# A change to a kernel

A Trainium2 kernel in raw Bass. Each change is traced through the code before it is run; then its result is given, and at the end why.

## The inputs

From the reference program:

~~~python
kernel_name = 'mk_vit_tower_cls_d1_tok_img768_r4_37ea9d'
~~~

The reference program's inputs, by name, type and shape:

~~~text
x: float32 [8, 3, 128, 128]
cls_tok: float32 [1, 1, 192]
L0_tok_patch_w: float32 [192, 3, 16, 16]
L0_tok_patch_b: float32 [192]
L0_tok_ln_g: float32 [192]
L0_tok_ln_b: float32 [192]
L0_tok_qkv_w: float32 [192, 576]
L0_tok_qkv_b: float32 [576]
L0_tok_proj_w: float32 [192, 192]
L0_tok_proj_b: float32 [192]
L0_tok_ff1_w: float32 [192, 768]
L0_tok_ff1_b: float32 [768]
L0_tok_ff2_w: float32 [768, 192]
L0_tok_ff2_b: float32 [192]
L0_attn_qkv_w: float32 [576, 192]
L0_attn_proj_w: float32 [192, 192]
L0_attn_proj_b: float32 [192]
L0_attn_rand_matrix: float32 [12, 16, 32]
L0_ffn_norm1_w: float32 [192]
L0_ffn_norm1_b: float32 [192]
L0_ffn_qkv_w: float32 [576, 192]
L0_ffn_qkv_b: float32 [576]
L0_ffn_proj_w: float32 [192, 192]
L0_ffn_proj_b: float32 [192]
L0_ffn_norm2_w: float32 [192]
L0_ffn_norm2_b: float32 [192]
L0_ffn_w_gate: float32 [192, 8]
L0_ffn_W1: float32 [8, 192, 768]
L0_ffn_b1: float32 [8, 768]
L0_ffn_W2: float32 [8, 768, 192]
L0_ffn_b2: float32 [8, 192]
~~~

## The kernel

This version passes the check below. Parts that the changes do not touch are left out, as marked.

~~~python
from contextlib import ExitStack
import numpy as np
import concourse.bass as bass
from concourse import mybir
F32 = mybir.dt.float32
F32R = mybir.dt.float32r
ALU = mybir.AluOpType
ACT = mybir.ActivationFunctionType
AXX = mybir.AxisListType.X
IMAGES = 8
PATCHES = 64
TOKENS = PATCHES + 1
D = 192
CH = 96
KC = D // CH
HEADS = 12
HD = D // HEADS
PAD = 32
HPC = 128 // PAD
HC = HEADS // HPC
HIDDEN = 768
FC = HIDDEN // 128
EXPERTS = 8
GROUPS = 2
GI = IMAGES // GROUPS
ALL = IMAGES * TOKENS
NG = GI * TOKENS
GATE_ROWS = 104
GATE_TILES = ALL // GATE_ROWS
EPS = 1e-5
DENOM_EPS = 1e-12
FEATURES = 2 * HD
SCALE = float(HD) ** -0.5
# ... lines 34 to 38 left out
def build_tower(nc, dram, out):
    ctx = ExitStack()
    with ctx:
        def sem(name):
            return ctx.enter_context(nc.semaphore(name))
        cursor = [-(-nc.sbuf_base // 64) * 64]
        def reserve(nbytes):
            at = cursor[0]
            cursor[0] += -(-nbytes // 64) * 64
            return at
        def place(name, shape, at, dt=F32):
            return nc.alloc_sbuf_tensor_at(name, shape, dt, offset=at)
        def own(name, shape, dt=F32):
            return place(name, shape, reserve(4 * int(np.prod(shape[1:]))), dt)
# ... lines 53 to 64 left out
        def vec(name, c=None):
            i = 2 * COLS96.index(name)
            return cols96[:, i:i + KC] if c is None else cols96[:, i + c:i + c + 1]
        def col(name, j):
            i = 0
            for n, w in COLS128:
                if n == name:
                    return cols128[:, i + j:i + j + 1]
                i += w
# ... lines 74 to 77 left out
        at_xc = reserve(4 * KC * ALL)
# ... lines 79 to 91 left out
        def tok_place(name, shape):
            t = place(name, shape, tok_off[0])
            tok_off[0] += 4 * int(np.prod(shape[1:]))
            return t
# ... lines 96 to 120 left out
        hg = place("hg", [128, FC, ALL], at_u)
        hh = place("hh", [128, FC, ALL], at_u + 4 * FC * ALL, F32R)
        hl = place("hl", [128, FC, ALL], at_u + 4 * 2 * FC * ALL, F32R)
# ... lines 124 to 132 left out
        w1f = own("w1f", [CH, KC, HIDDEN])
        w2f = own("w2f", [128, FC, D])
        n1, n2 = 4 * KC * HIDDEN, 4 * FC * D
        at_s = [reserve(2 * n1 + 2 * n2), at_s1]
        w1h = [place(f"w1h{s}", [CH, KC, HIDDEN], at_s[s], F32R) for s in range(2)]
        w1l = [place(f"w1l{s}", [CH, KC, HIDDEN], at_s[s] + n1, F32R) for s in range(2)]
        w2h = [place(f"w2h{s}", [128, FC, D], at_s[s] + 2 * n1, F32R) for s in range(2)]
        w2l = [place(f"w2l{s}", [128, FC, D], at_s[s] + 2 * n1 + n2, F32R) for s in range(2)]
        gate_b = [own(f"gate_b{s}", [128, ALL]) for s in range(2)]
        gh = place("gh", [128, ALL], at_xc)
        gates_T = place("gates_T", [EXPERTS, ALL], at_sq)
        outbuf = z
        xh = own("xh", [CH, KC, ALL], F32R)
        xl = own("xl", [CH, KC, ALL], F32R)
        logit = own("logit", [GATE_ROWS, GATE_TILES, EXPERTS])
        cmp_gt = own("cmp_gt", [GATE_ROWS, GATE_TILES, EXPERTS, EXPERTS])
        cmp_eq = own("cmp_eq", [GATE_ROWS, GATE_TILES, EXPERTS, EXPERTS])
        rank = own("rank", [GATE_ROWS, GATE_TILES * EXPERTS])
        gsum = own("gsum", [GATE_ROWS, GATE_TILES])
        gates = own("gates", [GATE_ROWS, GATE_TILES, EXPERTS])
        ps = ctx.enter_context(nc.psum_tensor("ps", [128, 8, 512], F32))
        gates_dram = nc.dram_tensor("gates_by_expert", [EXPERTS, ALL], F32, kind="Internal").ap()
        PS = FC // 2
# ... lines 156 to 169 left out
        consts_set = sem("consts_set")
# ... lines 171 to 225 left out
        perf_rden = sem("perf_rden")
        perf_odone = sem("perf_odone")
        xh_ready = sem("xh_ready")
        xl_ready = sem("xl_ready")
        gl_ready = sem("gl_ready")
        gchain = sem("gchain")
        gexp = sem("gexp")
        gt_ready = sem("gt_ready")
        gt_taken = sem("gt_taken")
        g_stored = sem("g_stored")
        g_loaded = [sem(f"g_loaded{s}") for s in range(2)]
        w1_loaded = sem("w1_loaded")
        w2_loaded = sem("w2_loaded")
        w1_hi = sem("w1_hi")
        w1_lo = sem("w1_lo")
        w2_hi = sem("w2_hi")
        w2_lo = sem("w2_lo")
        e1_ready = sem("e1_ready")
        e1_gelu = sem("e1_gelu")
        gated = sem("gated")
        h_hi = sem("h_hi")
        h_lo = sem("h_lo")
        hidden_read = sem("hidden_read")
        y_ready = sem("y_ready")
        base_ready = sem("base_ready")
# ... lines 251 to 253 left out
        def cols(g, tokens):
            return slice(g * GI * tokens, (g + 1) * GI * tokens)
        MEAN, VAR, PT0, VB, OB = (4, 5), (6, 7), 3, 5, 6
        KLB, PVB, KVB, POB = 0, 1, 2, 3
        @block.sync
        def _(sp):
            for i in range(PS):
                k = slice(2 * i, 2 * i + 2)
                sp.dma_start(patch_w[:, k], dram["patch_w"][:, k]).then_inc(loaded[f"patch_w{i}"], 16)
                sp.dma_start(patches[:, k], dram["patches"][:, k]).then_inc(loaded[f"patches{i}"], 16)
            for name, dst in loads:
                sp.dma_start(dst[:], dram[name]).then_inc(loaded[name], 16)
                if name == "tok_wo":
                    sp.dma_start(w1f[:], dram["w1"][0]).then_inc(w1_loaded, 16)
                    sp.dma_start(w2f[:], dram["w2"][0]).then_inc(w2_loaded, 16)
            sp.wait_ge(gt_taken, 2)
            sp.dma_start(gates_dram, gates_T[:]).then_inc(g_stored, 16)
            sp.wait_ge(g_stored, 16)
            sp.dma_start(gate_b[0][:], gates_dram[0:1, :].partition_broadcast(128)).then_inc(g_loaded[0], 16)
            def next_expert(u, s, row):
                sp.wait_ge(w1_lo, u)
                sp.dma_start(w1f[:], row(dram["w1"])).then_inc(w1_loaded, 16)
                sp.wait_ge(w2_lo, u)
                sp.dma_start(w2f[:], row(dram["w2"])).then_inc(w2_loaded, 16)
            def next_gates(u, s):
                sp.dma_start(gate_b[s][:], gates_dram[bass.ds(u, 1), :].partition_broadcast(128)
                             ).then_inc(g_loaded[s], 16)
            sp.dma_start(gate_b[1][:], gates_dram[1:2, :].partition_broadcast(128)).then_inc(g_loaded[1], 16)
            next_expert(1, 1, lambda w: w[1])
            with sp.Fori(0, (EXPERTS - 2) // 2) as i:
                for s in range(2):
                    u = 2 * i + (2 + s)
                    next_expert(u, s, lambda w: w[bass.ds(u, 1)].rearrange("o p k n -> (o p) k n"))
                    sp.wait_ge(gated, FC * (u - 1))
                    next_gates(u, s)
            for g in range(GROUPS):
                sp.wait_ge(out_ready, g + 1)
                sp.dma_start(out[:, :, cols(g, TOKENS)], outbuf[:, :, cols(g, TOKENS)]).then_inc(stored, 16)
            sp.wait_ge(stored, 16 * GROUPS)
        @block.gpsimd
        def _(pool):
            def copies(T, q_src, x_src, q_read, x_read, before):
                def one(b):
                    n = before + b
                    if not (isinstance(n, int) and n == 0):
                        pool.wait_ge(q_read, n)
                    nc.gpsimd.tensor_copy(q_img[:, :, 0:T], q_src[:, :, bass.ds(b * T, T)]).then_inc(q_copied, 1)
                    if not (isinstance(n, int) and n == 0):
                        pool.wait_ge(x_read, n)
                    nc.gpsimd.tensor_copy(x_img[:, :, 0:T], x_src[:, :, bass.ds(b * T, T)]).then_inc(x_copied, 1)
                one(0)
                with pool.Fori(1, IMAGES) as b:
                    one(b)
            def lo1(s, u):
                pool.wait_ge(w1_hi, u + 1)
                nc.gpsimd.tensor_tensor(w1l[s][:], w1f[:], w1h[s][:].bitcast(F32), ALU.subtract).then_inc(w1_lo, 1)
            def lo2(s, u):
                pool.wait_ge(w2_hi, u + 1)
                nc.gpsimd.tensor_tensor(w2l[s][:], w2f[:], w2h[s][:].bitcast(F32), ALU.subtract).then_inc(w2_lo, 1)
            pool.wait_ge(q_taken, GROUPS * HC)
            copies(PATCHES, qT, ffo, s_ready, v_ready, 0)
            lo1(0, 0)
            pool.wait_ge(f_done, 2 * GROUPS * HC)
            copies(TOKENS, fk, nrm, kl_ready, perf_vready, 0)
            pool.wait_ge(q_taken, 2 * GROUPS * HC)
            copies(TOKENS, qT, nrm, s_ready, v_ready, IMAGES)
            for g in range(GROUPS):
                c = cols(g, TOKENS)
                pool.wait_ge(xh_ready, g + 1)
                nc.gpsimd.tensor_tensor(xl[:, :, c], nrm[:, :, c], xh[:, :, c].bitcast(F32),
                                        ALU.subtract).then_inc(xl_ready, 1)
            def iteration(u, s, last=False):
                if not last:
                    lo1(1 - s, u + 1)
                lo2(s, u)
            iteration(0, 0)
            with pool.Fori(0, (EXPERTS - 2) // 2) as i:
                iteration(2 * i + 1, 1)
                iteration(2 * i + 2, 0)
            iteration(EXPERTS - 1, 1, last=True)
        @block.scalar
        def _(act):
# ... lines 336 to 350 left out
            def affine(ready, before, w, b, dst, done):
                for g in range(GROUPS):
                    act.wait_ge(ready, before + g + 1)
                    for c in range(KC):
                        last = nc.scalar.activation(dst[:, c, cols(g, TOKENS)], z[:, c, cols(g, TOKENS)],
                                                    ACT.Identity, scale=vec(w, c), bias=vec(b, c))
                    last.then_inc(done, 1)
            def gelus(f):
                for g in range(GROUPS):
                    for m in range(FC):
                        t = (f * GROUPS + g) * FC + m
                        act.wait_ge(ff1_ready, t + 1)
                        nc.scalar.activation(hid[:, m, cols(g, PATCHES)], ps[:, t % 4, 0:GI * PATCHES],
                                             ACT.Gelu_apprx_tanh, bias=col("tok_ff1_b", m)).then_inc(ff1_gelu, 1)
            def take_q(a, T, bias):
                for g in range(GROUPS):
                    for c in range(HC):
                        t = (a * GROUPS + g) * HC + c
                        act.wait_ge(q_ready, t + 1)
                        nc.scalar.activation(qT[:, c, cols(g, T)], ps[:, t % 2, 0:GI * T], ACT.Identity,
                                             bias=col(bias, c)).then_inc(q_taken, 1)
            def attention(a, T):
                def exp(b):
                    n = IMAGES * a + b
                    act.wait_ge(sub_done, n + 1)
                    act.wait_ge(pt_ready, n)
                    nc.scalar.activation(eprob[0:T, :, 0:T], prob[0:T, :, 0:T], ACT.Exp,
                                         scale=SCALE).then_inc(exp_done, 1)
                def take_v(b):
                    n = IMAGES * a + b
                    act.wait_ge(v_ready, n + 1)
                    nc.scalar.copy(vpad[0:T, :, 0:HD],
                                   ps[0:T, VB, 0:D].rearrange("p (h d) -> p h d", d=HD)).then_inc(v_taken, 1)
                def take_pt(b):
                    n = IMAGES * a + b
                    act.wait_ge(pt_ready, n + 1)
                    half = HEADS // 2
                    for j in range(2):
                        last = nc.scalar.copy(
                            probT[0:T, half * j:half * (j + 1), 0:T],
                            ps[0:T, PT0 + j, 0:half * T].rearrange("p (h t) -> p h t", t=T))
                    last.then_inc(pt_taken, 1)
                def reciprocal(b):
                    n = IMAGES * a + b
                    act.wait_ge(den_ready, n + 1)
                    nc.scalar.activation(lden[:, :, 0:T], den[:, :, 0:T], ACT.Ln).then_inc(den_log, 1)
                    act.wait_ge(den_log, n + 1)
                    nc.scalar.activation(rden[:, :, 0:T], lden[:, :, 0:T], ACT.Exp,
                                         scale=-1.0).then_inc(rden_ready, 1)
# ... lines 400 to 408 left out
            def exp_and_log():
                nc.scalar.preload_act_table_set("natural_log_exp_and_others")
            exp_and_log()
            act.wait_ge(loaded["cols96"], 16)
            for g in range(GROUPS):
# ... lines 414 to 418 left out
                last.then_inc(tokx_ready, 1)
            act.wait_ge(consts_set, 2)
            layernorm(0, PATCHES)
            act.wait_ge(loaded["cols128"], 16)
# ... lines 423 to 428 left out
            act.wait_ge(w1_loaded, 16)
            nc.scalar.copy(w1h[0][:], w1f[:]).then_inc(w1_hi, 1)
            layernorm(1, TOKENS)
            for g in range(GROUPS):
# ... lines 433 to 445 left out
            def take_kv(b):
                act.wait_ge(kv_ready, b + 1)
                for j in range(HPC):
                    r = slice(PAD * j, PAD * (j + 1))
                    last = nc.scalar.activation(
                        kvbd[r, :, r], ps[r, KVB, 0:HC * 128].rearrange("p (c n) -> p c n", c=HC)[:, :, r],
                        ACT.Copy, scale=1.0 / FEATURES)
                last.then_inc(kv_taken, 1)
            def key_features(b):
                act.wait_ge(kl_ready, b + 1)
                nc.scalar.activation(kfeat[:], ps[0:TOKENS, KLB, 0:HC * 128], ACT.Exp).then_inc(kf_done, 1)
                act.wait_ge(perf_vready, b + 1)
                nc.scalar.copy(vpad[:, :, 0:HD],
                               ps[0:TOKENS, PVB, 0:D].rearrange("p (h d) -> p h d", d=HD)
                               ).then_inc(perf_vtaken, 1)
# ... lines 461 to 480 left out
            def hi1(s, u):
                act.wait_ge(w1_loaded, 16 * (u + 1))
                nc.scalar.copy(w1h[s][:], w1f[:]).then_inc(w1_hi, 1)
            def hi2(s, u):
                act.wait_ge(w2_loaded, 16 * (u + 1))
                nc.scalar.copy(w2h[s][:], w2f[:]).then_inc(w2_hi, 1)
            def rounded(u, m):
                t = FC * u + m
                act.wait_ge(gated, t + 1)
                nc.scalar.copy(hh[:, m, :], gh[:]).then_inc(h_hi, 1)
            def gelu(u, m):
                t = FC * u + m
                act.wait_ge(e1_ready, t + 1)
                p = 2 * (m % 2)
                first = sum(w for _, w in COLS128[:7])
                nc.scalar.activation(hg[:, m, :].rearrange("p (g t) -> p g t", g=GROUPS), ps[:, p:p + 2, 0:NG],
                                     ACT.Gelu, bias=cols128[:, bass.ds(first + t, 1)]).then_inc(e1_gelu, 1)
            def iteration(u, s, first=False, last=False):
                for m in range(FC):
                    if not first:
                        rounded(u - 1, m)
                    gelu(u, m)
                    if m == 1 and not last:
                        hi1(1 - s, u + 1)
                    if m == 3:
                        hi2(s, u)
            iteration(0, 0, first=True)
            with act.Fori(0, (EXPERTS - 2) // 2) as i:
                iteration(2 * i + 1, 1)
                iteration(2 * i + 2, 0)
            iteration(EXPERTS - 1, 1, last=True)
            for m in range(FC):
                if m == FC - 1:
                    act.wait_ge(hidden_read, 1)
                rounded(EXPERTS - 1, m)
        @block.vector
        def _(dve):
            def layernorm(n, T, src, wait_src, dst=None):
                for g in range(GROUPS):
                    c, v = cols(g, T), GROUPS * n + g + 1
                    wait_src(g)
                    dve.wait_ge(ln_mean, v)
                    mean = ps[0:CH, MEAN[g], 0:GI * T].unsqueeze(1).to_broadcast([CH, KC, GI * T])
                    nc.vector.tensor_tensor(xc[:, :, c], src[:, :, c], mean, ALU.subtract).then_inc(ln_xc, 1)
                for g in range(GROUPS):
# ... lines 526 to 528 left out
                    r = rstd[:, c].unsqueeze(1).to_broadcast([CH, KC, GI * T])
                    nc.vector.tensor_tensor((dst or z)[:, :, c], xc[:, :, c], r, ALU.mult).then_inc(ln_z, 1)
            def take_k(a, T, bias):
                for g in range(GROUPS):
                    for c in range(HC):
                        t = (a * GROUPS + g) * HC + c
                        dve.wait_ge(k_ready, t + 1)
                        nc.vector.scalar_tensor_tensor(
                            kbd[:, c, :, cols(g, T)],
                            ps[:, 2 + t % 2, 0:GI * T].unsqueeze(1).to_broadcast([128, HPC, GI * T]),
                            col(bias, c),
                            headmask[:].unsqueeze(2).to_broadcast([128, HPC, GI * T]),
                            ALU.add, ALU.mult).then_inc(k_taken, 1)
            shuffle = [HD + i % HD for i in range(PAD)]
            def attention(a, T):
                first = IMAGES * a
                def centre(n):
                    dve.wait_ge(s_ready, n + 1)
                    sc = ps[0:T, 0:HC, 0:HPC * T].rearrange("p c (h t) -> p c h t", t=T)
                    nc.vector.tensor_reduce(rowmax[0:T, :].rearrange("p (c h) -> p c h", c=HC), sc,
                                            AXX, ALU.max).then_inc(max_ready, 1)
                    dve.wait_ge(max_ready, n + 1)
                    dve.wait_ge(exp_done, n)
                    m = rowmax[0:T, :].rearrange("p (c h) -> p c h", c=HC).unsqueeze(3).to_broadcast(
                        [T, HC, HPC, T])
                    nc.vector.tensor_tensor(
                        prob[0:T, :, 0:T].rearrange("p (c h) t -> p c h t", c=HC), sc, m,
                        ALU.subtract).then_inc(sub_done, 1)
                def normalise(n1):
                    dve.wait_ge(consts_set, 3)
                    dve.wait_ge(o_ready, n1)
                    o = ps[:, OB, 0:HC * T].rearrange("p (c t) -> p c t", t=T)
                    nc.vector.stream_shuffle(den[:, :, 0:T], o, shuffle).then_inc(den_ready, 1)
                    dve.wait_ge(rden_ready, n1)
                    nc.vector.tensor_tensor(oT[:, :, bass.ds((n1 - first - 1) * T, T)], o, rden[:, :, 0:T],
                                            ALU.mult).then_inc(o_done, 1)
                centre(first)
                centre(first + 1)
                with dve.Fori(first + 1, first + IMAGES - 1) as n:
                    centre(n + 1)
                    normalise(n)
                normalise(first + IMAGES - 1)
                normalise(first + IMAGES)
            def take_proj(p, T, fn):
                for g in range(GROUPS):
                    for m in range(KC):
                        dve.wait_ge(proj_ready, 4 * p + 2 * g + m + 1)
                        fn(m, cols(g, T), ps[0:CH, 4 + 2 * g + m, 0:GI * T]).then_inc(proj_taken, 1)
            def proj_bias(i, name):
                dve.wait_ge(pbe_ready, i + 1)
                nc.vector.tensor_tensor(proj_b_eff[:, i, :], ps[0:CH, 7, 0:KC], vec(name),
                                        ALU.add).then_inc(pbe_done, 1)
                dve.wait_ge(pbe_done, i + 1)
            nc.vector.memset(vpad[:], 1.0).then_inc(consts_set, 1)
            nc.vector.memset(eps_col[:], EPS).then_inc(consts_set, 1)
            nc.vector.memset(kvbd[:], 0.0).then_inc(consts_set, 1)
            dve.wait_ge(loaded["pos"], 16)
            dve.wait_ge(loaded["cols96"], 16)
            for c in range(KC):
                last = nc.vector.tensor_scalar(pos_b[:, c, :], pos[:, c, :], vec("tok_ln_b", c), None, ALU.add)
            last.then_inc(posb_ready, 1)
            layernorm(0, PATCHES, tokx, lambda g: dve.wait_ge(tokx_ready, g + 1))
            dve.wait_ge(posb_ready, 1)
            for g in range(GROUPS):
                c = cols(g, PATCHES)
# ... lines 594 to 600 left out
            def take_ff2(f, fn):
                for g in range(GROUPS):
                    for m in range(KC):
                        dve.wait_ge(ff2_ready, 4 * f + 2 * g + m + 1)
                        fn(g, m, cols(g, PATCHES), ps[0:CH, 4 + 2 * g + m, 0:GI * PATCHES]).then_inc(ff2_taken, 1)
# ... lines 606 to 614 left out
            nc.vector.tensor_copy(h_img[:, :, :, 0],
                                  vec("cls").unsqueeze(2).to_broadcast([CH, KC, IMAGES])).then_inc(cls_set, 1)
            take_ff2(1, lambda g, m, c, p: nc.vector.scalar_tensor_tensor(
                h_img[:, m, GI * g:GI * (g + 1), 1:TOKENS], p.rearrange("p (b t) -> p b t", t=PATCHES),
                vec("tok_ff2_b", m), x1[:, m, c].rearrange("p (b t) -> p b t", t=PATCHES),
                ALU.add, ALU.add))
            dve.wait_ge(cls_set, 1)
            layernorm(1, TOKENS, h, lambda g: dve.wait_ge(ff2_taken, 4 + 2 * (g + 1)), nrm)
            for g in range(GROUPS):
                for c in range(2 * HC):
                    t = 2 * HC * g + c
                    dve.wait_ge(f_lin, t + 1)
                    dst = fq if c < HC else fk
                    nc.vector.tensor_tensor(dst[:, c % HC, cols(g, TOKENS)], flin[:, t % 2, :],
                                            ps[:, t % 4, 0:NG], ALU.mult).then_inc(f_done, 1)
            with dve.Fori(1, IMAGES + 1) as n:
                dve.wait_ge(consts_set, 3)
                dve.wait_ge(perf_oready, n)
                o = ps[:, POB, 0:HC * TOKENS].rearrange("p (c t) -> p c t", t=TOKENS)
                nc.vector.stream_shuffle(den[:], o, shuffle).then_inc(perf_den, 1)
                dve.wait_ge(perf_den, n)
                nc.vector.tensor_scalar(rden[:], den[:], DENOM_EPS, None, ALU.max).then_inc(clamp_done, 1)
                dve.wait_ge(clamp_done, n)
                nc.vector.reciprocal(lden[:], rden[:]).then_inc(perf_rden, 1)
                dve.wait_ge(perf_rden, n)
                nc.vector.tensor_tensor(oT[:, :, bass.ds((n - 1) * TOKENS, TOKENS)], o, lden[:],
                                        ALU.mult).then_inc(perf_odone, 1)
            take_proj(1, TOKENS, lambda m, c, p: nc.vector.scalar_tensor_tensor(
                h[:, m, c], p, vec("perf_proj_b", m), h[:, m, c], ALU.add, ALU.add))
            layernorm(2, TOKENS, h, lambda g: dve.wait_ge(proj_taken, 4 + 2 * (g + 1)), x2)
            for g in range(GROUPS):
                c = cols(g, TOKENS)
                nc.vector.tensor_tensor(rstd2[:, c], ps[0:CH, VAR[g], 0:NG], rstd[:, c], ALU.mult
                                        ).then_inc(twice_half, 1)
                dve.wait_ge(twice_half, g + 1)
                nc.vector.tensor_tensor(rstd2[:, c], rstd2[:, c], rstd[:, c], ALU.mult).then_inc(twice_var, 1)
            for g in range(GROUPS):
                c = cols(g, TOKENS)
                dve.wait_ge(twice_rstd, g + 1)
                dve.wait_ge(ln_z, 2 * GROUPS + g + 1)
                nc.vector.tensor_tensor(z[:, :, c], x2[:, :, c],
                                        rstd2[:, c].unsqueeze(1).to_broadcast([CH, KC, NG]),
                                        ALU.mult).then_inc(twice_z, 1)
            take_k(1, TOKENS, "ffn_k_b")
            proj_bias(1, "ffn_proj_b")
            attention(1, TOKENS)
            take_proj(2, TOKENS, lambda m, c, p: nc.vector.scalar_tensor_tensor(
                xp[:, m, c], p, proj_b_eff[:, 1, m:m + 1], x2[:, m, c], ALU.add, ALU.add))
            layernorm(3, TOKENS, xp, lambda g: dve.wait_ge(proj_taken, 8 + 2 * (g + 1)))
            nc.vector.tensor_tensor(h[:], h[:], xp[:], ALU.add).then_inc(base_ready, 1)
            steps = [0]
            def step(ins):
                steps[0] += 1
                ins.then_inc(gchain, 1)
                dve.wait_ge(gchain, steps[0])
            TT, EE = GATE_TILES, EXPERTS
# ... lines 671 to 686 left out
            dve.wait_ge(gexp, 1)
            step(nc.vector.tensor_tensor(gates[:], gates[:], rank[:].rearrange("p (t e) -> p t e", e=EE), ALU.mult))
            step(nc.vector.tensor_reduce(gsum[:], gates[:], AXX, ALU.add))
            step(nc.vector.reciprocal(gsum[:], gsum[:]))
            step(nc.vector.tensor_tensor(gates[:], gates[:],
                                         gsum[:].unsqueeze(2).to_broadcast([GATE_ROWS, TT, EE]), ALU.mult))
            dve.wait_ge(gt_ready, 1)
            n = 4 * GATE_ROWS
            nc.vector.tensor_copy(gates_T[:, 0:n], ps[0:EE, 5, 0:n]).then_inc(gt_taken, 1)
            nc.vector.tensor_copy(gates_T[:, n:ALL], ps[0:EE, 6, 0:GATE_ROWS]).then_inc(gt_taken, 1)
            def iteration(u, s, turn):
                dve.wait_ge(g_loaded[s], 16 * (turn + 1))
                for m in range(FC):
                    t = FC * u + m
                    dve.wait_ge(e1_gelu, t + 1)
                    if not (isinstance(t, int) and t == 0):
                        dve.wait_ge(h_lo, t)
                    nc.vector.tensor_tensor(gh[:], hg[:, m, :], gate_b[s][:], ALU.mult).then_inc(gated, 1)
                    dve.wait_ge(h_hi, t + 1)
                    nc.vector.tensor_tensor(hl[:, m, :], gh[:], hh[:, m, :].bitcast(F32),
                                            ALU.subtract).then_inc(h_lo, 1)
            iteration(0, 0, 0)
            with dve.Fori(0, (EXPERTS - 2) // 2) as i:
                iteration(2 * i + 1, 1, i)
                iteration(2 * i + 2, 0, i + 1)
            iteration(EXPERTS - 1, 1, (EXPERTS - 2) // 2)
            dve.wait_ge(base_ready, 1)
            for g in range(GROUPS):
                for m in range(KC):
                    dve.wait_ge(y_ready, 2 * g + m + 1)
                    last = nc.vector.tensor_tensor(outbuf[:, m, cols(g, TOKENS)], h[:, m, cols(g, TOKENS)],
                                                   ps[0:CH, 4 + 2 * g + m, 0:NG], ALU.add)
                last.then_inc(out_ready, 1)
        @block.tensor
        def _(pe):
            def product(dst, pairs):
                for i, (lhsT, rhs) in enumerate(pairs):
                    last = nc.tensor.matmul(dst, lhsT, rhs, start=i == 0, stop=i == len(pairs) - 1)
                return last
            def layernorm(n, T, src, wait_src):
                for g in range(GROUPS):
                    wait_src(g)
                    product(ps[0:CH, MEAN[g], 0:GI * T],
                            [(mean_w[:], src[:, k, cols(g, T)]) for k in range(KC)]).then_inc(ln_mean, 1)
                for g in range(GROUPS):
                    pe.wait_ge(ln_sq, GROUPS * n + g + 1)
                    product(ps[0:CH, VAR[g], 0:GI * T],
                            [(mean_w[:], sq[:, k, cols(g, T)]) for k in range(KC)]).then_inc(ln_var, 1)
# ... lines 735 to 750 left out
            def queries_keys(a, blk, T, src, wait_src):
                for g in range(GROUPS):
                    wait_src(g)
                    for c in range(HC):
                        t = (a * GROUPS + g) * HC + c
                        if t >= 2:
                            pe.wait_ge(q_taken, t - 1)
                            pe.wait_ge(k_taken, t - 1)
                        for w, bank, done in ((wq, t % 2, q_ready), (wk, 2 + t % 2, k_ready)):
                            product(ps[:, bank, 0:GI * T],
                                    [(w[blk][:, k, c * 128:(c + 1) * 128], src[:, k, cols(g, T)])
                                     for k in range(KC)]).then_inc(done, 1)
            def value_bias(blk, name):
                for m in range(KC):
                    last = product(ps[0:CH, 7, m:m + 1],
                                   [(wo[blk][:, c, m * CH:(m + 1) * CH], col(name, c)) for c in range(HC)])
                last.then_inc(pbe_ready, 1)
            def values(b, k, T, blk, bank, taken, before, done):
                pe.wait_ge(x_copied, IMAGES * k + b + 1)
                if not (isinstance(b, int) and before + b == 0):
                    pe.wait_ge(taken, before + b)
                product(ps[0:T, bank, 0:D],
                        [(x_img[:, c, 0:T], wv[blk][:, c, :]) for c in range(KC)]).then_inc(done, 1)
            def attention(a, k, T, blk):
                first = IMAGES * a
                def scores(n):
                    pe.wait_ge(q_copied, n + IMAGES * (k - a) + 1)
                    if not (isinstance(n, int) and n == 0):
                        pe.wait_ge(sub_done, n)
                    for c in range(HC):
                        last = nc.tensor.matmul(
                            ps[0:T, c, 0:HPC * T].rearrange("p (h t) -> p h t", t=T),
                            q_img[:, c, 0:T], kbd[:, c, :, bass.ds((n - first) * T, T)], start=True, stop=True)
                    last.then_inc(s_ready, 1)
                def vals(n):
                    pe.wait_ge(x_copied, n + IMAGES * (k - a) + 1)
                    if not (isinstance(n, int) and n == 0):
                        pe.wait_ge(v_taken, n)
                    product(ps[0:T, VB, 0:D],
                            [(x_img[:, c, 0:T], wv[blk][:, c, :]) for c in range(KC)]).then_inc(v_ready, 1)
                def transposes(n):
                    have("ident")
                    pe.wait_ge(exp_done, n + 1)
                    if not (isinstance(n, int) and n == 0):
                        pe.wait_ge(pt_taken, n)
                    for i in range(HEADS):
                        j, o = divmod(i, HEADS // 2)
                        last = nc.tensor.transpose(ps[0:T, PT0 + j, o * T:(o + 1) * T], eprob[0:T, i, 0:T],
                                                   ident[0:T, 0:T])
                    last.then_inc(pt_ready, 1)
                def output_free(n1):
                    if not (isinstance(n1, int) and n1 == 1):
                        pe.wait_ge(o_done, n1 - 1)
                def weigh(n1):
                    pe.wait_ge(consts_set, 1)
                    pe.wait_ge(pt_taken, n1)
                    pe.wait_ge(v_taken, n1)
                    for i in range(HEADS):
                        c, j = divmod(i, HPC)
                        last = nc.tensor.matmul(ps[PAD * j:PAD * (j + 1), OB, c * T:(c + 1) * T],
                                                vpad[0:T, i, :], probT[0:T, i, 0:T], start=True, stop=True)
                    last.then_inc(o_ready, 1)
                def step(n, last=False):
                    if not last:
                        scores(n + 1)
                    output_free(n)
                    vals(n)
                    weigh(n)
                    transposes(n)
# ... lines 820 to 830 left out
            def project(blk, T, wait_src):
                for g in range(GROUPS):
                    wait_src(g)
                    for m in range(KC):
                        product(ps[0:CH, 4 + 2 * g + m, 0:GI * T],
                                [(wo[blk][:, c, m * CH:(m + 1) * CH], oT[:, c, cols(g, T)])
                                 for c in range(HC)]).then_inc(proj_ready, 1)
            def have(*names):
                for name in names:
                    pe.wait_ge(loaded[name], 16)
# ... lines 841 to 850 left out
            have("mean_w")
            layernorm(0, PATCHES, tokx, lambda g: pe.wait_ge(tokx_ready, g + 1))
            have("ff1_w", "ff2_w")
            feed_forward(0, id0, lambda g: pe.wait_ge(id0_ready, g + 1))
            have("tok_wq", "tok_wk", "tok_wv", "tok_wo", "ident", "cols128")
            queries_keys(0, "tok", PATCHES, ffo, lambda g: pe.wait_ge(ff2_taken, 2 * (g + 1)))
            value_bias("tok", "tok_v_b")
            attention(0, 0, PATCHES, "tok")
            project("tok", PATCHES, lambda g: pe.wait_ge(o_done, GI * (g + 1)))
            feed_forward(1, x1, lambda g: pe.wait_ge(proj_taken, 2 * (g + 1)))
            pe.wait_ge(cls_set, 1)
            layernorm(1, TOKENS, h, lambda g: pe.wait_ge(ff2_taken, 4 + 2 * (g + 1)))
            have("perf_wq", "perf_wk", "rand_w", "perf_wv", "perf_wo")
            for g in range(GROUPS):
# ... lines 865 to 881 left out
            def key_logits(b):
                pe.wait_ge(q_copied, IMAGES + b + 1)
                pe.wait_ge(kf_done, b)
                for c in range(HC):
                    last = nc.tensor.matmul(ps[0:TOKENS, KLB, c * 128:(c + 1) * 128], q_img[:, c, :],
                                            rand_w[:, c, :], start=True, stop=True)
                last.then_inc(kl_ready, 1)
            def perf_values(b):
                values(b, 1, TOKENS, "perf", PVB, perf_vtaken, 0, perf_vready)
            def keys_values(b):
                pe.wait_ge(kf_done, b + 1)
                pe.wait_ge(perf_vtaken, b + 1)
                for c in range(HC):
                    last = nc.tensor.matmul(ps[:, KVB, c * 128:(c + 1) * 128], kfeat[:, c * 128:(c + 1) * 128],
                                            vpad[:, c * HPC:(c + 1) * HPC, :], start=True, stop=True)
                last.then_inc(kv_ready, 1)
            def perf_out(b):
                pe.wait_ge(kv_taken, b + 1)
                if not (isinstance(b, int) and b == 0):
                    pe.wait_ge(perf_odone, b)
                for c in range(HC):
                    last = nc.tensor.matmul(ps[:, POB, c * TOKENS:(c + 1) * TOKENS], kvbd[:, c, :],
                                            qT[:, c, bass.ds(b * TOKENS, TOKENS)], start=True, stop=True)
                last.then_inc(perf_oready, 1)
# ... lines 906 to 909 left out
            def perf_step(b):
                keys_values(b)
                key_logits(b + 1)
                perf_values(b + 1)
                perf_out(b)
# ... lines 915 to 918 left out
            perf_out(IMAGES - 1)
            project("perf", TOKENS, lambda g: pe.wait_ge(perf_odone, GI * (g + 1)))
            layernorm(2, TOKENS, h, lambda g: pe.wait_ge(proj_taken, 4 + 2 * (g + 1)))
            have("ffn_wq", "ffn_wk", "ffn_wv", "ffn_wo", "w_gate", "b2")
            queries_keys(1, "ffn", TOKENS, nrm, lambda g: pe.wait_ge(aff, g + 1))
            value_bias("ffn", "ffn_v_b")
            attention(1, 2, TOKENS, "ffn")
            project("ffn", TOKENS, lambda g: pe.wait_ge(o_done, IMAGES + GI * (g + 1)))
            layernorm(3, TOKENS, xp, lambda g: pe.wait_ge(proj_taken, 8 + 2 * (g + 1)))
            pe.wait_ge(aff, 2 * GROUPS)
            for t in range(GATE_TILES):
                last = product(ps[0:GATE_ROWS, 4, t * EXPERTS:(t + 1) * EXPERTS],
                               [(nrm[:, k, t * GATE_ROWS:(t + 1) * GATE_ROWS], w_gate[:, k, :])
                                for k in range(KC)])
            last.then_inc(gl_ready, 1)
            def gates_by_expert():
                pe.wait_ge(gchain, 13)
                for t in range(GATE_TILES):
                    bank, o = (5, t * GATE_ROWS) if t < 4 else (6, 0)
                    last = nc.tensor.transpose(ps[0:EXPERTS, bank, o:o + GATE_ROWS], gates[:, t, :],
                                               ident[0:GATE_ROWS, 0:GATE_ROWS])
                last.then_inc(gt_ready, 1)
            def second_biases():
                pe.wait_ge(gt_taken, 2)
                for g in range(GROUPS):
                    for m in range(KC):
                        nc.tensor.matmul(ps[0:CH, 4 + 2 * g + m, 0:NG], b2[:, m * CH:(m + 1) * CH],
                                         gates_T[:, cols(g, TOKENS)], start=True, stop=False)
            def first_layer(u, s, m):
                t = FC * u + m
                if not (isinstance(t, int) and t < 2):
                    pe.wait_ge(e1_gelu, t - 1)
                p = 2 * (m % 2)
                w = slice(m * 128, (m + 1) * 128)
                for g in range(GROUPS):
                    c = cols(g, TOKENS)
                    last = product(ps[:, p + g, 0:NG],
                                   [pair for k in range(KC) for pair in
                                    ((w1h[s][:, k, w], xh[:, k, c]), (w1h[s][:, k, w], xl[:, k, c]),
                                     (w1l[s][:, k, w], xh[:, k, c]))])
                last.then_inc(e1_ready, 1)
            def second_layer(u, s, m, last_expert=False):
                pe.wait_ge(h_lo, FC * u + m + 1)
                for g in range(GROUPS):
                    c = cols(g, TOKENS)
                    for o in range(KC):
                        w = slice(o * CH, (o + 1) * CH)
                        dst = ps[0:CH, 4 + 2 * g + o, 0:NG]
                        end = last_expert and m == FC - 1
                        nc.tensor.matmul(dst, w2h[s][:, m, w], hh[:, m, c], start=False, stop=False)
                        nc.tensor.matmul(dst, w2h[s][:, m, w], hl[:, m, c], start=False, stop=False)
                        last = nc.tensor.matmul(dst, w2l[s][:, m, w], hh[:, m, c], start=False, stop=end)
                        if end:
                            last.then_inc(y_ready, 1)
                return last
            def iteration(u, s):
                pe.wait_ge(w1_lo, u + 1)
                for m in range(FC):
                    first_layer(u, s, m)
                    if m == 0:
                        pe.wait_ge(w2_lo, u)
                    last = second_layer(u - 1, 1 - s, m)
                return last
            pe.wait_ge(xl_ready, GROUPS)
            pe.wait_ge(w1_lo, 1)
            for m in range(FC):
                first_layer(0, 0, m)
                if m == 3:
                    gates_by_expert()
            second_biases()
            with pe.Fori(0, (EXPERTS - 2) // 2) as i:
                iteration(2 * i + 1, 1)
                iteration(2 * i + 2, 0)
            iteration(EXPERTS - 1, 1).then_inc(hidden_read, 1)
            pe.wait_ge(w2_lo, EXPERTS)
            for m in range(FC):
                second_layer(EXPERTS - 1, 1, m, last_expert=True)
def positions():
    p = np.arange(PATCHES, dtype=np.float32)[:, None]
    i = np.arange(D // 2, dtype=np.float32)[None, :]
    angle = (p / np.power(np.float32(10000.0), np.float32(2.0) * i / np.float32(D))).astype(np.float32)
    table = np.zeros((PATCHES, D), np.float32)
    table[:, 0::2] = np.sin(angle)
    table[:, 1::2] = np.cos(angle)
    return table
def layout(a):
    def rows(w, part):
        return w.reshape(-1, part, w.shape[-1]).transpose(1, 0, 2)
    def pad_cols(w, twice=False):
        out = np.zeros((D, HEADS, PAD), np.float32)
        out[:, :, :HD] = w.reshape(D, HEADS, HD)
        if twice:
            out[:, :, HD:] = w.reshape(D, HEADS, HD)
        return rows(out.reshape(D, HEADS * PAD), CH)
    def pad_rows(w):
        out = np.zeros((HEADS, PAD, D), np.float32)
        out[:, :HD] = w.reshape(HEADS, HD, D)
        return rows(out.reshape(HEADS * PAD, D), 128)
    def pad_vec(v):
        out = np.zeros((HEADS, PAD), np.float32)
        out[:, :HD] = v.reshape(HEADS, HD)
        return out.reshape(HC, 128).T
# ... lines 1021 to 1066 left out
def kernel(**inputs):
    import concourse.bacc as _bacc
    from concourse.bass_utils import run_bass_kernel_spmd as _run
    nc = _bacc.Bacc("TRN2", target_bir_lowering=False, num_devices=1)
    arrays, dram = {}, {}
    for name, v in layout({k: np.asarray(v) for k, v in inputs.items()}).items():
        arrays[f"in_{name}"] = v
        dram[name] = nc.dram_tensor(f"in_{name}", v.shape, F32, kind="ExternalInput").ap()
    out = nc.dram_tensor("out_tokens", (CH, KC, ALL), F32, kind="ExternalOutput").ap()
    build_tower(nc, dram, out)
    got = _run(nc, [arrays], core_ids=[0]).results[0]["out_tokens"]
    return np.ascontiguousarray(np.asarray(got).transpose(2, 1, 0).reshape(IMAGES, TOKENS, D))
~~~

## The check

Each version is built for the chip and then run in the instruction-level simulator with its race detector on. The run must end, and the outputs must be finite and agree with the reference within bounds. A version can fail by a data race, a semaphore race, a deadlock, NaN or inf, wrong values, a read of memory that it has not written, or a refusal by the build. The simulator fills memory that was never written with NaN and refuses most reads of bytes that still belong to an earlier tile.

## Change 1, to the kernel above

~~~diff
--- before.py
+++ after.py
@@ -139,8 +139,9 @@
         w2h = [place(f"w2h{s}", [128, FC, D], at_s[s] + 2 * n1, F32R) for s in range(2)]
         w2l = [place(f"w2l{s}", [128, FC, D], at_s[s] + 2 * n1 + n2, F32R) for s in range(2)]
         gate_b = [own(f"gate_b{s}", [128, ALL]) for s in range(2)]
-        gh = place("gh", [128, ALL], at_xc)
+        gh = [place(f"gh{j}", [128, ALL], at_xc + 4 * ALL * j) for j in range(2)]
         gates_T = place("gates_T", [EXPERTS, ALL], at_sq)
+        ones_row = own("ones_row", [1, 128])
         outbuf = z
         xh = own("xh", [CH, KC, ALL], F32R)
         xl = own("xl", [CH, KC, ALL], F32R)
@@ -232,6 +233,8 @@
         gexp = sem("gexp")
         gt_ready = sem("gt_ready")
         gt_taken = sem("gt_taken")
+        g0_ready = sem("g0_ready")
+        g0_taken = sem("g0_taken")
         g_stored = sem("g_stored")
         g_loaded = [sem(f"g_loaded{s}") for s in range(2)]
         w1_loaded = sem("w1_loaded")
@@ -266,24 +269,26 @@
                 if name == "tok_wo":
                     sp.dma_start(w1f[:], dram["w1"][0]).then_inc(w1_loaded, 16)
                     sp.dma_start(w2f[:], dram["w2"][0]).then_inc(w2_loaded, 16)
-            sp.wait_ge(gt_taken, 2)
-            sp.dma_start(gates_dram, gates_T[:]).then_inc(g_stored, 16)
-            sp.wait_ge(g_stored, 16)
-            sp.dma_start(gate_b[0][:], gates_dram[0:1, :].partition_broadcast(128)).then_inc(g_loaded[0], 16)
-            def next_expert(u, s, row):
+            def first_weights(u, row):
                 sp.wait_ge(w1_lo, u)
                 sp.dma_start(w1f[:], row(dram["w1"])).then_inc(w1_loaded, 16)
+            def second_weights(u, row):
                 sp.wait_ge(w2_lo, u)
                 sp.dma_start(w2f[:], row(dram["w2"])).then_inc(w2_loaded, 16)
             def next_gates(u, s):
                 sp.dma_start(gate_b[s][:], gates_dram[bass.ds(u, 1), :].partition_broadcast(128)
                              ).then_inc(g_loaded[s], 16)
+            first_weights(1, lambda w: w[1])
+            sp.wait_ge(gt_taken, 2)
+            sp.dma_start(gates_dram, gates_T[:]).then_inc(g_stored, 16)
+            sp.wait_ge(g_stored, 16)
             sp.dma_start(gate_b[1][:], gates_dram[1:2, :].partition_broadcast(128)).then_inc(g_loaded[1], 16)
-            next_expert(1, 1, lambda w: w[1])
+            second_weights(1, lambda w: w[1])
             with sp.Fori(0, (EXPERTS - 2) // 2) as i:
                 for s in range(2):
                     u = 2 * i + (2 + s)
-                    next_expert(u, s, lambda w: w[bass.ds(u, 1)].rearrange("o p k n -> (o p) k n"))
+                    first_weights(u, lambda w: w[bass.ds(u, 1)].rearrange("o p k n -> (o p) k n"))
+                    second_weights(u, lambda w: w[bass.ds(u, 1)].rearrange("o p k n -> (o p) k n"))
                     sp.wait_ge(gated, FC * (u - 1))
                     next_gates(u, s)
             for g in range(GROUPS):
@@ -487,7 +492,7 @@
             def rounded(u, m):
                 t = FC * u + m
                 act.wait_ge(gated, t + 1)
-                nc.scalar.copy(hh[:, m, :], gh[:]).then_inc(h_hi, 1)
+                nc.scalar.copy(hh[:, m, :], gh[m % 2][:]).then_inc(h_hi, 1)
             def gelu(u, m):
                 t = FC * u + m
                 act.wait_ge(e1_ready, t + 1)
@@ -510,8 +515,8 @@
                 iteration(2 * i + 2, 0)
             iteration(EXPERTS - 1, 1, last=True)
             for m in range(FC):
-                if m == FC - 1:
-                    act.wait_ge(hidden_read, 1)
+                if m >= FC - 2:
+                    act.wait_ge(hidden_read, EXPERTS // 2 - 1 + m - (FC - 2))
                 rounded(EXPERTS - 1, m)
         @block.vector
         def _(dve):
@@ -555,7 +560,7 @@
                         prob[0:T, :, 0:T].rearrange("p (c h) t -> p c h t", c=HC), sc, m,
                         ALU.subtract).then_inc(sub_done, 1)
                 def normalise(n1):
-                    dve.wait_ge(consts_set, 3)
+                    dve.wait_ge(consts_set, 4)
                     dve.wait_ge(o_ready, n1)
                     o = ps[:, OB, 0:HC * T].rearrange("p (c t) -> p c t", t=T)
                     nc.vector.stream_shuffle(den[:, :, 0:T], o, shuffle).then_inc(den_ready, 1)
@@ -581,6 +586,7 @@
                 dve.wait_ge(pbe_done, i + 1)
             nc.vector.memset(vpad[:], 1.0).then_inc(consts_set, 1)
             nc.vector.memset(eps_col[:], EPS).then_inc(consts_set, 1)
+            nc.vector.memset(ones_row[:], 1.0).then_inc(consts_set, 1)
             nc.vector.memset(kvbd[:], 0.0).then_inc(consts_set, 1)
             dve.wait_ge(loaded["pos"], 16)
             dve.wait_ge(loaded["cols96"], 16)
@@ -628,7 +634,7 @@
                     nc.vector.tensor_tensor(dst[:, c % HC, cols(g, TOKENS)], flin[:, t % 2, :],
                                             ps[:, t % 4, 0:NG], ALU.mult).then_inc(f_done, 1)
             with dve.Fori(1, IMAGES + 1) as n:
-                dve.wait_ge(consts_set, 3)
+                dve.wait_ge(consts_set, 4)
                 dve.wait_ge(perf_oready, n)
                 o = ps[:, POB, 0:HC * TOKENS].rearrange("p (c t) -> p c t", t=TOKENS)
                 nc.vector.stream_shuffle(den[:], o, shuffle).then_inc(perf_den, 1)
@@ -694,22 +700,32 @@
             n = 4 * GATE_ROWS
             nc.vector.tensor_copy(gates_T[:, 0:n], ps[0:EE, 5, 0:n]).then_inc(gt_taken, 1)
             nc.vector.tensor_copy(gates_T[:, n:ALL], ps[0:EE, 6, 0:GATE_ROWS]).then_inc(gt_taken, 1)
-            def iteration(u, s, turn):
-                dve.wait_ge(g_loaded[s], 16 * (turn + 1))
+            for g in range(GROUPS):
+                dve.wait_ge(g0_ready, g + 1)
+                nc.vector.tensor_copy(gate_b[0][:, cols(g, TOKENS)], ps[:, 4 + 3 * g, 0:NG]).then_inc(g0_taken, 1)
+            def gate(t, m, s):
+                dve.wait_ge(e1_gelu, t + 1)
+                nc.vector.tensor_tensor(gh[m % 2][:], hg[:, m, :], gate_b[s][:], ALU.mult).then_inc(gated, 1)
+            def iteration(u, s, turn, last=False):
                 for m in range(FC):
                     t = FC * u + m
-                    dve.wait_ge(e1_gelu, t + 1)
                     if not (isinstance(t, int) and t == 0):
                         dve.wait_ge(h_lo, t)
-                    nc.vector.tensor_tensor(gh[:], hg[:, m, :], gate_b[s][:], ALU.mult).then_inc(gated, 1)
+                    if m < FC - 1:
+                        gate(t + 1, m + 1, s)
+                    elif not last:
+                        dve.wait_ge(g_loaded[1 - s], 16 * (turn + 1))
+                        gate(t + 1, 0, 1 - s)
                     dve.wait_ge(h_hi, t + 1)
-                    nc.vector.tensor_tensor(hl[:, m, :], gh[:], hh[:, m, :].bitcast(F32),
+                    nc.vector.tensor_tensor(hl[:, m, :], gh[m % 2][:], hh[:, m, :].bitcast(F32),
                                             ALU.subtract).then_inc(h_lo, 1)
+            dve.wait_ge(g0_taken, GROUPS)
+            gate(0, 0, 0)
             iteration(0, 0, 0)
             with dve.Fori(0, (EXPERTS - 2) // 2) as i:
                 iteration(2 * i + 1, 1, i)
                 iteration(2 * i + 2, 0, i + 1)
-            iteration(EXPERTS - 1, 1, (EXPERTS - 2) // 2)
+            iteration(EXPERTS - 1, 1, 0, last=True)
             dve.wait_ge(base_ready, 1)
             for g in range(GROUPS):
                 for m in range(KC):
@@ -938,8 +954,13 @@
                     last = nc.tensor.transpose(ps[0:EXPERTS, bank, o:o + GATE_ROWS], gates[:, t, :],
                                                ident[0:GATE_ROWS, 0:GATE_ROWS])
                 last.then_inc(gt_ready, 1)
+            def first_gates():
+                pe.wait_ge(gt_taken, 2)
+                for g in range(GROUPS):
+                    nc.tensor.matmul(ps[:, 4 + 3 * g, 0:NG], ones_row[:], gates_T[0:1, cols(g, TOKENS)],
+                                     start=True, stop=True).then_inc(g0_ready, 1)
             def second_biases():
-                pe.wait_ge(gt_taken, 2)
+                pe.wait_ge(g0_taken, GROUPS)
                 for g in range(GROUPS):
                     for m in range(KC):
                         nc.tensor.matmul(ps[0:CH, 4 + 2 * g + m, 0:NG], b2[:, m * CH:(m + 1) * CH],
@@ -976,20 +997,27 @@
                 for m in range(FC):
                     first_layer(u, s, m)
                     if m == 0:
+                        if not isinstance(u, int):
+                            second_layer(u - 2, s, FC - 1)
+                        continue
+                    if m == 1:
                         pe.wait_ge(w2_lo, u)
-                    last = second_layer(u - 1, 1 - s, m)
+                        if isinstance(u, int):
+                            second_biases()
+                    last = second_layer(u - 1, 1 - s, m - 1)
                 return last
             pe.wait_ge(xl_ready, GROUPS)
             pe.wait_ge(w1_lo, 1)
             for m in range(FC):
                 first_layer(0, 0, m)
-                if m == 3:
+                if m == FC - 2:
                     gates_by_expert()
-            second_biases()
-            with pe.Fori(0, (EXPERTS - 2) // 2) as i:
-                iteration(2 * i + 1, 1)
-                iteration(2 * i + 2, 0)
-            iteration(EXPERTS - 1, 1).then_inc(hidden_read, 1)
+            first_gates()
+            iteration(1, 1)
+            with pe.Fori(1, EXPERTS // 2) as i:
+                iteration(2 * i, 0)
+                iteration(2 * i + 1, 1).then_inc(hidden_read, 1)
+            second_layer(EXPERTS - 2, 0, FC - 1).then_inc(hidden_read, 1)
             pe.wait_ge(w2_lo, EXPERTS)
             for m in range(FC):
                 second_layer(EXPERTS - 1, 1, m, last_expert=True)
~~~

### Trace

1. Hunks in order.
 - `gh` becomes two tiles at `at_xc` and `at_xc + 4*ALL`; new `ones_row` [1,128].
 - New semaphores `g0_ready`, `g0_taken`.
 - SP: `next_expert` is split. `first_weights(1)` moves before the gates wait. The load of `gate_b[0]` for expert 0 is removed.
 - ACT: `rounded` reads `gh[m % 2]`; the tail waits `hidden_read` at m=4 and m=5.
 - DVE: `consts_set` waits become 4; memset of `ones_row`; PSUM banks 4 and 7 copied to `gate_b[0]`; `gate` runs one step ahead.
 - PE: `first_gates` into banks 4 and 7; `second_biases` waits `g0_taken` and moves into iteration 1; `second_layer` lags one step more; loop range 1..3; `hidden_read` is incremented in the loop and once after it.

2. Space. `at_xc = reserve(4 * KC * ALL)` = 4160 bytes. `gh[0]` takes 0..2079 and `gh[1]` takes 2080..4159, so both fit exactly. `ones_row` adds 512 bytes; the total cannot be formed because placements are left out. `gh[1]` covers the second chunk of `xc`, last used in layernorm 3. DVE's first gate follows the gate logits, which follow the affine of that layernorm's z, so those uses are over.

3. `consts_set`. The memsets now give vpad 1, eps 2, ones 3, kvbd 4. ACT's wait for 2 still means vpad and eps; PE's wait for 1 still means vpad. Could `kvbd` be used before its memset is covered? DVE's `normalise` in the first attention waits 4, and `o_done` feeds everything leading to `take_kv`. The count matches the new position.

4. `first_gates`. lhsT `ones_row[:]` has K=1, M=128; rhs `gates_T[0:1, ...]` is 260 columns, both F32 starting at partition 0, output 260 fp32 in one bank. It equals a broadcast of row 0. `ones_row` is ordered by DVE's wait for 4, long before `gt_taken`; `gates_T` by `pe.wait_ge(gt_taken, 2)`. Old contents: bank 4 held the gate logits, consumed by DVE before the gates; bank 7 held VAR of group 1, consumed before z. Banks 5 and 6 are the transposes and are not touched here. DVE copies bank 4 after `g0_ready` 1 and bank 7 after 2, so PE writing bank 7 does not meet DVE in bank 4.

5. `second_biases` now waits `g0_taken` 2, so both copies are over, and the earlier DVE reads of banks 5 and 6 come before them. `start=True` then opens banks 4..7 on 96 rows. The first accumulating matmul is `second_layer(0, 0, 0)`, after it at m=1 of `iteration(1, 1)`. In `iteration(1, 1)` u is an int, so m=0 issues no second layer. Inside the loop u is an expression, so the biases are not reissued.

6. Coverage of `second_layer`. u=1: expert 0, m 0..4. u=2: expert 0 m=5 from slot 0, then expert 1 m 0..4 from slot 1. u=7: expert 5 m=5 from slot 1, then expert 6 m 0..4. After the loop: expert 6 m=5, then expert 7 whole. Each pair occurs once. `w2_lo >= u` covers expert u-1, and m=5 comes later still.

7. Slot reuse. `hi2(s, u)` runs after `gelu(u, 3)`, hence after `first_layer(u, 3)`. The last reader of the slot, `second_layer(u-2, s, 5)`, stands at m=0 of the same PE iteration. The Trainium skill states that matmuls start and complete in program order, so `e1_ready` covers it. `hi1(1-s, u+1)` follows `gelu(u, 1)`, after all of `first_layer(u-1)`.

8. `hh` reuse. `rounded(u-1, m)` overwrites what `second_layer(u-2, m)` reads. For m=5 it follows `gelu(u, 4)`, so PE is past m=0 of iteration u. For m=0 it follows `gelu(u-1, 5)`; the read sat at m=1 of iteration u-1. For m=4 it follows `gelu(u, 3)`; the read sat at m=5 of iteration u-1. At the tail, `gelu(7, 5)` proves `second_layer(6, 3)` but not m=4 or m=5. The third loop increment sits on `second_layer(6, 0, 4)`, and ACT waits 4-1=3 for it; the increment after the loop makes 4 for m=5. `hl` is written after `h_hi`, so it inherits this order.

9. `gh` reuse. In step t DVE waits `h_lo` t, then writes `gh` for t+1, the slot of t-1. `h_lo` t follows both `h_hi` t and the subtract of t-1. FC=6 is even, so parity holds across experts. The subtract's read of `gh` is ordered through `gated`, ACT and `h_hi`. `hg` is overwritten only after `rounded(u-1, m)` saw `gated`.

10. Gate counters. `g_loaded[0]` now sees experts 2, 4, 6 at 16, 32, 48; `g_loaded[1]` sees 1, 3, 5, 7 at 16..64. `iteration(0,0,0)` waits `g_loaded[1]` 16 for expert 1. i=0: expert 1 waits `g_loaded[0]` 16 for expert 2; expert 2 waits `g_loaded[1]` 32 for expert 3. i=2: expert 6 waits 64 for expert 7. Expert 7 is last and waits for none. SP overwrites the slot after `gated` FC*(u-1), all gates of expert u-2. Each reload follows a consumer of the previous load, so two loads on one semaphore do not overlap.

11. Deadlock by the look-ahead? DVE at (u, m) needs `gelu(u, m+1)` before it finishes h_lo of t. That needs `first_layer(u, m+1)`, preceded on PE by `second_layer(u-1, m-1)`, whose `h_lo` is six or more steps back. At m=5 it needs `gelu(u+1, 0)`: ACT passes `rounded(u, 0)`, already gated; PE passes `second_layer(u-1, 4)`, already available. The cycle does not form. At the end `h_lo` 42 needs `e1_gelu` 43, available; `gelu(7, 5)` needs PE past `second_layer(6, 3)`, `h_lo` 40, also available.

12. Weight waits. ACT's `hi1(1, 1)` in iteration 0 needs `w1_loaded` 32; SP issues that after `w1_lo` 1 alone. `second_weights(1)` follows `gt_taken`, and its `w2_lo` 1 comes from `hi2(0, 0)` at m=3 with `w2_loaded` 16 already there. For u=2, `w1_lo` 2 and `w2_lo` 2 come in the order ACT and Pool produce them, and `gated` 6 comes from DVE's gates of expert 0. `gates_by_expert` after m=4 leaves `first_layer(0, 5)` waiting for `e1_gelu` 4, behind PE's wait for `gchain` 13.

13. Does the earlier load expose `w1h[1]`? It lies at `at_s1`, whose placement is left out. ACT formerly wrote it after the gate round trip; now after `e1_ready` 2. That is still after all attention and gate-logit work on PE, and after the DVE work feeding it. Only something used later without order could clash, and no printed line puts it there.

14. Weighing: no fault is found. The riskiest new access is ACT's tail overwrite of `hh` for m=4 and m=5, closed by `act.wait_ge(hidden_read, EXPERTS // 2 - 1 + m - (FC - 2))`. The remaining doubt is the unseen `at_s1`. The forecast is a pass.

Verdict before the run: it passes the check (chance of passing: 86 in 100).

### Result

The version passed the check.

## Why change 1 passed

A near version deadlocked:

~~~text
DeadlockException: Deadlock detected!
simulate(): machine quiescent with 30 timeline(s) still parked — deadlock:
  core 0 I-1408: parked on SemWait { wait: SyncWait { sync_type: semaphore, id: 213, ant_name: Some("h_hi"), wait_mode: sem_ge_imm, wait_value: Some(48), wait_reg: None }, receive_overhead_ns: 7 }
  core 0 I-225: parked on SemWait { wait: SyncWait { sync_type: semaphore, id: 218, ant_name: Some("out_ready"), wait_mode: sem_ge_imm, wait_value: Some(1), wait_reg: None }, receive_overhead_ns: 0 }
[cut]
~~~

From that version to this one:

~~~diff
--- before.py
+++ after.py
@@ -517,5 +517,5 @@
             for m in range(FC):
                 if m >= FC - 2:
-                    act.wait_ge(hidden_read, m - (FC - 3))
+                    act.wait_ge(hidden_read, EXPERTS // 2 - 1 + m - (FC - 2))
                 rounded(EXPERTS - 1, m)
         @block.vector
@@ -1005,5 +1005,6 @@
                         if isinstance(u, int):
                             second_biases()
-                    second_layer(u - 1, 1 - s, m - 1)
+                    last = second_layer(u - 1, 1 - s, m - 1)
+                return last
             pe.wait_ge(xl_ready, GROUPS)
             pe.wait_ge(w1_lo, 1)
@@ -1016,5 +1017,5 @@
             with pe.Fori(1, EXPERTS // 2) as i:
                 iteration(2 * i, 0)
-                iteration(2 * i + 1, 1)
+                iteration(2 * i + 1, 1).then_inc(hidden_read, 1)
             second_layer(EXPERTS - 2, 0, FC - 1).then_inc(hidden_read, 1)
             pe.wait_ge(w2_lo, EXPERTS)
~~~

The place most likely to break is ACT's tail. `rounded(7, 4)` and `rounded(7, 5)` overwrite `hh` chunks that PE still has to read for expert 6. `gelu(7, 5)` proves PE only past `second_layer(6, 3)`, so these two need their own semaphore.

In the passing version `iteration(2 * i + 1, 1).then_inc(hidden_read, 1)` runs for i = 1, 2, 3, and its third increment sits on `second_layer(6, 0, 4)`. The increment after the loop is the fourth, on `second_layer(6, 0, 5)`. ACT's `EXPERTS // 2 - 1 + m - (FC - 2)` gives 3 at m=4 and 4 at m=5, so each wait meets exactly the read it guards.

The near version waited `m - (FC - 3)`, that is 1 and 2, but incremented `hidden_read` only once, after the loop. The wait for 2 could never be met, so `rounded(7, 5)` never ran. The message agrees: one wait is parked on `h_hi` at 48, the increment of that last copy, and another on `out_ready` at 1. The ACT wait itself is not in the printed part of the message, but the code fixes it: one increment exists and a wait for 2 is reached, and the diff changes only the increments and waits of `hidden_read`.

The rule, from the code: a wait guards a compute access if its value reaches an increment that sits on that access or on a later compute instruction of the same engine, loop trips included, and the value must not exceed the sum of the increments that can be issued before the wait passes.

The trace in hindsight. The forecast was right. Step 8 decided it: it found that `gelu(7, 5)` leaves m=4 and m=5 uncovered, and counted three loop increments plus one against waits of 3 and 4. 

Steps 9 to 11 close the look-ahead in `gh`, the gate loads and the possible wait cycle with counts that recompute. Step 13 rested on the left-out placement at `at_s1`; the passing run reports no race there in the simulator, and settles nothing about the chip. Step 2 could not form the space total; the passing build shows that it fits.

To carry over. When a software pipeline is made one step deeper, find which buffer overwrites at the tail lose their implied order, and count the semaphore's increments, loop trips included, against each tail wait.
